# A change to a kernel

A Trainium2 kernel in Tile for eight cores. Each change is traced through the code before it is run; then its result is given, and at the end why.

## The inputs

From the reference program:

~~~python
kernel_name = 'mk_adj_ffn_d1_adj_r2_ac410e'
~~~

The reference program's inputs, by name, type and shape, before any split over the cores:

~~~text
x: bfloat16 [1354, 512]
adj: bfloat16 [1354, 1354]
L0_gnn_weight: bfloat16 [512, 512]
L0_gnn_bias: bfloat16 [512]
L0_ffn_norm_w: bfloat16 [512]
L0_ffn_w_macro: bfloat16 [4, 512]
L0_ffn_w_micro: bfloat16 [4, 2, 512]
L0_ffn_w1: bfloat16 [8, 1024, 512]
L0_ffn_w2: bfloat16 [8, 512, 1024]
~~~

## The kernel

This version passes the check below.

~~~python
import concourse.bass as bass
from concourse import mybir
BF = mybir.dt.bfloat16
F32 = mybir.dt.float32
ACT = mybir.ActivationFunctionType
OP = mybir.AluOpType
AX = mybir.AxisListType
ET = mybir.EngineType
G8 = [list(range(8))]
N, D, E, F = 1354, 512, 8, 1024
T, C = 85, 64
TP = 86
JT = [128] * 10 + [74]
EULER = 2.718281828459045
DA = 256
def input_shard_spec():
    return {}
def kernel(tc, ins, outs):
    nc = tc.nc
    PSUM = bass.MemoryType.PSUM
    with (
        tc.tile_pool(name="sb", bufs=1) as sb,
        tc.tile_pool(name="mm", bufs=4, space=PSUM) as pmm,
        tc.tile_pool(name="mp", bufs=2, space=PSUM) as pmp,
        tc.tile_pool(name="zt", bufs=2, space=PSUM) as pzt,
        tc.manual_schedule(engines={ET.PE, ET.DVE, ET.Activation, ET.Pool, ET.SP}),
    ):
        body(nc, tc, ins, outs, sb, pmm, pmp, pzt)
def body(nc, tc, ins, outs, sb, pmm, pmp, pzt):
    x, adj = ins["x"], ins["adj"]
    wg, bg = ins["L0_gnn_weight"], ins["L0_gnn_bias"]
    nw, wma, wmi = ins["L0_ffn_norm_w"], ins["L0_ffn_w_macro"], ins["L0_ffn_w_micro"]
    w1, w2 = ins["L0_ffn_w1"], ins["L0_ffn_w2"]
    out = outs[0]
    pe, dve, act, pool = nc.tensor, nc.vector, nc.scalar, nc.gpsimd
    def mm():
        return pmm.tile([128, 512], F32, name="mm", tag="mm")
    def tpt():
        return pmm.tile([128, 1024], BF, name="tpt", tag="mm")
    def mpt():
        return pmp.tile([128, 512], F32, name="mp", tag="mp")
    def ztt():
        return pzt.tile([128, 512], F32, name="zt", tag="zt")
    def mat(o, lhsT, rhs, start, stop):
        pe.matmul(o, lhsT=lhsT, rhs=rhs, start=start, stop=stop, skip_group_check=True)
    pact = act.partition_id()
    xa = sb.tile([128, 11, D], BF, name="xa")
    adjr = sb.tile([T, 2, N], BF, name="adjr")
    xo = sb.tile([T, 2, D], BF, name="xo")
    wgs = sb.tile([128, 4, D], BF, name="wgs")
    r13 = sb.tile([13, D], BF, name="r13")
    bgs = sb.tile([1, D], BF, name="bgs")
    w1n = sb.tile([128, 8, D], BF, name="w1n")
    w2n = sb.tile([128, 4, F], BF, name="w2n")
    for a, b in ((0, 2), (2, 4), (4, 6), (6, 8), (8, 10)):
        nc.sync.dma_start(out=xa[:, a:b, :], in_=x[a * 128 : b * 128, :].rearrange("(t p) d -> p t d", p=128))
    nc.sync.dma_start(out=xa[:74, 10, :], in_=x[1280:1354, :])
    rs_a = act.snap((pact * 1184) // 7)
    act.dma_start(out=adjr[:], in_=adj[bass.ds(rs_a, 170), :].rearrange("(p h) j -> p h j", h=2))
    act.dma_start(out=xo[:], in_=x[bass.ds(rs_a, 170), :].rearrange("(p h) d -> p h d", h=2))
    act.dma_start(out=wgs[:], in_=wg[:, :].rearrange("(k p) d -> p k d", p=128))
    ident = sb.tile([128, 128], BF, name="ident")
    pool.memset(ident[:], 0.0)
    pool.affine_select(out=ident[:], in_=ident[:], compare_op=OP.not_equal, fill=1.0, base=0,
                       pattern=[[-1, 128]], channel_multiplier=1)
    eps5 = sb.tile([128, 1], F32, name="eps5")
    pool.memset(eps5[:], 1e-5)
    pool.dma_start(out=r13[0:4, :], in_=wma[:, :])
    pool.dma_start(out=r13[4:12, :], in_=wmi[:, :, :].rearrange("g e d -> (g e) d"))
    pool.dma_start(out=r13[12:13, :], in_=nw[:].unsqueeze(0))
    pool.dma_start(out=bgs[:], in_=bg[:].unsqueeze(0))
    eps6 = sb.tile([128, 1], F32, name="eps6")
    pool.memset(eps6[:], 1e-6)
    ones = sb.tile([128, 170], BF, name="ones")
    pool.memset(ones[:], 1.0)
    omean = sb.tile([128, 128], BF, name="omean")
    pool.memset(omean[:], -1.0 / D)
    tri = sb.tile([T, T], BF, name="tri")
    pool.affine_select(out=tri[:], in_=ones[:T, :T], compare_op=OP.is_ge, fill=0.0, base=0,
                       pattern=[[1, T]], channel_multiplier=-1)
    iot = sb.tile([T, C], BF, name="iot")
    pool.iota(iot[:], pattern=[[1, C]], base=1, channel_multiplier=0, allow_small_or_imprecise_dtypes=True)
    tie = sb.tile([T, 4, 4], F32, name="tie")
    pool.memset(tie[:], 0.0)
    pool.affine_select(out=tie[:], in_=tie[:], compare_op=OP.is_gt, fill=1e-37, base=0,
                       pattern=[[1, 4], [-1, 4]], channel_multiplier=0)
    eul = sb.tile([T, 2, 8], F32, name="eul")
    pool.memset(eul[:], EULER)
    wx = [sb.tile([128, 4, 25], BF, name=f"wx{L}") for L in range(2)]
    pool.memset(wx[0][:, :, 12:13], -1.0 / D)
    pool.memset(wx[1][:, :, 12:13], 0.0)
    warm = sb.tile([128, 1], F32, name="warm")
    act.activation(warm[:], eps5[:], ACT.Sqrt)
    st = sb.tile([128, 11, 6], F32, name="st")
    mv = sb.tile([128, 11, 2], F32, name="mv")
    acc = sb.tile([128, 11, 2], F32, name="acc")
    junk = sb.tile([128, D], BF, name="junk")
    rst = sb.tile([128, 11], F32, name="rst")
    adjT = sb.tile([128, 11, 2, T], BF, name="adjT")
    adjS = sb.tile([128, 11, 2 * T], BF, name="adjS")
    def stats(j):
        P = JT[j]
        dve.bn_stats(st[:P, j, :], xa[:P, j, :])
        dve.bn_aggr(mv[:P, j, :], st[:P, j, :])
    def stats_act(j):
        P = JT[j]
        act.activation(junk[:P, :], xa[:P, j, :], ACT.Identity, accum_out=acc[:P, j, 0:1])
        act.activation(junk[:P, :], xa[:P, j, :], ACT.Square, accum_out=acc[:P, j, 1:2])
        pool.tensor_tensor(mv[:P, j, 0:1], acc[:P, j, 0:1], acc[:P, j, 0:1], OP.mult)
        pool.tensor_scalar(mv[:P, j, 0:1], mv[:P, j, 0:1], 1.0 / (D * D), None, OP.mult)
        pool.tensor_scalar(mv[:P, j, 1:2], acc[:P, j, 1:2], 1.0 / D, None, OP.mult)
        pool.tensor_tensor(mv[:P, j, 1:2], mv[:P, j, 1:2], mv[:P, j, 0:1], OP.subtract)
    def rstd(j0, j1):
        P = JT[j0]
        act.activation(rst[:P, j0:j1], mv[:P, j0:j1, 1], ACT.Sqrt, bias=eps5[:P, :])
        dve.reciprocal(rst[:P, j0:j1], rst[:P, j0:j1])
    def scale(eng, j):
        P = JT[j]
        eng.tensor_scalar(adjS[:P, j, :], adjT[:P, j].rearrange("p h t -> p (h t)"), rst[:P, j : j + 1], None, OP.mult)
    def adj_tr(a, b):
        t = tpt()
        P = JT[a]
        for j in range(a, b):
            for h in range(2):
                o = ((j - a) * 2 + h) * TP
                pe.transpose(t[:P, o : o + T], adjr[:, h, j * 128 : j * 128 + P], ident[:T, :T])
        act.copy(adjT[:P, a:b].rearrange("p j h t -> p (j h) t"),
                 t[:P, 0 : (b - a) * 2 * TP].rearrange("p (j t) -> p j t", t=TP)[:, :, 0:T])
    ax = [mm(), mm()]
    def ax_mm(j):
        P = JT[j]
        for k in range(4):
            mat(ax[k // 2][:, (k % 2) * 170 : (k % 2) * 170 + 170], xa[:P, j, k * 128 : (k + 1) * 128],
                adjS[:P, j], j == 0 and k % 2 == 0, j == 10)
    stats(0)
    stats_act(1)
    rstd(0, 1)
    rstd(1, 2)
    adj_tr(0, 4)
    scale(pool, 0)
    scale(pool, 1)
    stats(2)
    stats(3)
    rstd(2, 4)
    scale(pool, 2)
    scale(pool, 3)
    adj_tr(4, 8)
    for j in range(0, 4):
        ax_mm(j)
    stats(4)
    stats(5)
    rstd(4, 6)
    scale(pool, 4)
    scale(pool, 5)
    adj_tr(8, 10)
    adj_tr(10, 11)
    stats_act(7)
    for j in range(4, 6):
        ax_mm(j)
    stats(6)
    stats(8)
    rstd(6, 9)
    scale(dve, 6)
    scale(dve, 7)
    scale(dve, 8)
    for j in range(6, 9):
        ax_mm(j)
    wrT = sb.tile([128, 4, 13], F32, name="wrT")
    t = tpt()
    for k in range(4):
        pe.transpose(t[:, k * 14 : k * 14 + 13], r13[:, k * 128 : (k + 1) * 128], ident[:13, :13])
    wrf = sb.tile([128, 4, 12], F32, name="wrf")
    stats(9)
    stats(10)
    rstd(9, 10)
    rstd(10, 11)
    scale(dve, 9)
    scale(dve, 10)
    dve.tensor_copy(wrT[:], t[:, 0:56].rearrange("p (k c) -> p k c", c=14)[:, :, 0:13])
    dve.tensor_tensor(wrf[:], wrT[:, :, 0:12], wrT[:, :, 12:13].to_broadcast([128, 4, 12]), OP.mult)
    dve.tensor_copy(wx[1][:, :, 0:12], wrf[:])
    dve.tensor_tensor(wx[1][:, :, 13:25], wrf[:], wx[1][:, :, 0:12], OP.subtract)
    pw = nc.sync.snap(nc.sync.partition_id())
    nc.sync.dma_start(out=w1n[:], in_=w1[bass.ds(pw, 1), :, :].rearrange("o (t p) d -> p (o t) d", p=128))
    nc.sync.dma_start(out=w2n[:], in_=w2[bass.ds(pw, 1), :, :].rearrange("o (t p) f -> p (o t) f", p=128))
    xtp = [ztt(), ztt()]
    x1p = [mpt(), mpt()]
    for db in range(4):
        o = (db % 2) * 170
        mat(xtp[db // 2][:, o : o + 170], bgs[0:1, db * 128 : (db + 1) * 128], ones[0:1, 0:170], db % 2 == 0, False)
        for h in range(2):
            mat(xtp[db // 2][:, o + h * T : o + h * T + T], xo[:, h, db * 128 : (db + 1) * 128], ident[:T, :T], False, False)
    for h in range(2):
        mat(x1p[h][:T, :], ident[:T, :T], xo[:, h, :], True, False)
        mat(x1p[h][:T, :], ones[0:1, :T], bgs[:], False, False)
    for j in range(9, 11):
        ax_mm(j)
    wm = mm()
    for k in range(4):
        mat(wm[:, 0:25], omean[:], wx[1][:, k, :], k == 0, k == 3)
    wgc = sb.tile([128, 4, D], BF, name="wgc")
    wcm = mm()
    for k in range(4):
        mat(wcm[:], omean[:], wgs[:, k, :], k == 0, k == 3)
    axT = sb.tile([128, 4, 2 * T], BF, name="axT")
    act.copy(axT[:, 0:2, :].rearrange("p k t -> p (k t)"), ax[0][:, 0:340])
    dve.tensor_copy(axT[:, 2:4, :].rearrange("p k t -> p (k t)"), ax[1][:, 0:340])
    for k in range(4):
        dve.tensor_tensor(wgc[:, k, :], wgs[:, k, :], wcm[:], OP.add)
    for db in range(4):
        for k in range(4):
            mat(xtp[db // 2][:, (db % 2) * 170 : (db % 2) * 170 + 170], wgc[:, k, db * 128 : (db + 1) * 128], axT[:, k, :], False, k == 3)
    for k in range(4):
        mat(x1p[0][:T, :], axT[:, k, 0:T], wgc[:, k, :], False, k == 3)
    wms = sb.tile([128, 25], F32, name="wms")
    wc = sb.tile([128, 4, 12], F32, name="wc")
    act.copy(wms[:], wm[:, 0:25])
    pool.tensor_tensor(wms[:, 0:12], wms[:, 0:12], wms[:, 13:25], OP.add)
    pool.tensor_tensor(wc[:], wrf[:], wms[:, 0:12].unsqueeze(1).to_broadcast([128, 4, 12]), OP.add)
    pool.tensor_copy(wx[0][:, :, 0:12], wc[:])
    pool.tensor_tensor(wx[0][:, :, 13:25], wc[:], wx[0][:, :, 0:12], OP.subtract)
    w1T = sb.tile([128, 4, F], BF, name="w1T")
    w2T = sb.tile([128, 8, D], BF, name="w2T")
    def prep_w(i, eng):
        t = tpt()
        if i < 4:
            for f in range(8):
                pe.transpose(t[:, f * 128 : (f + 1) * 128], w1n[:, f, i * 128 : (i + 1) * 128], ident[:])
            dst = w1T[:, i, :]
        else:
            f0 = 2 * (i - 4)
            for f in range(2):
                for k in range(4):
                    pe.transpose(t[:, f * 512 + k * 128 : f * 512 + (k + 1) * 128],
                                 w2n[:, k, (f0 + f) * 128 : (f0 + f + 1) * 128], ident[:])
            dst = w2T[:, f0 : f0 + 2, :].rearrange("p f d -> p (f d)")
        if eng is act:
            act.copy(dst, t[:])
        else:
            eng.tensor_copy(dst, t[:])
    sel_st = [dict(), dict()]
    def evac_zT(L, zt):
        s = sel_st[L]
        s["zT"] = sb.tile([128, 4, 2 * T], BF, name=f"zT{L}")
        return s["zT"]
    def logits(L, lg, ks, first, last):
        zT = sel_st[L]["zT"]
        for h in range(2):
            for k in ks:
                mat(lg[:T, h * 32 : h * 32 + 25], zT[:, k, h * T : (h + 1) * T], wx[L][:, k, :],
                    first and h == 0 and k == ks[0], last and k == ks[-1])
    def select(L, lg):
        s = sel_st[L]
        lr = sb.tile([T, 2, 25], F32, name=f"lr{L}")
        ls = sb.tile([T, 2, 12], F32, name=f"ls{L}")
        df = sb.tile([T, 2, 4, 4], F32, name=f"df{L}")
        rank = sb.tile([T, 2, 4], F32, name=f"rank{L}")
        sel = sb.tile([T, 2, 4, 2], F32, name=f"sel{L}")
        mask = sb.tile([T, 2, 4, 2], BF, name=f"mask{L}")
        lgv = lg[:T, 0:64].rearrange("p (h c) -> p h c", h=2)
        dve.tensor_copy(lr[:], lgv[:, :, 0:25])
        dve.tensor_tensor(ls[:], lr[:, :, 0:12], lr[:, :, 13:25], OP.add)
        l = ls[:, :, 0:4]
        m = ls[:, :, 4:12].rearrange("p h (g e) -> p h g e", e=2)
        dve.tensor_tensor(df[:], l.unsqueeze(2).to_broadcast([T, 2, 4, 4]), l.unsqueeze(3).to_broadcast([T, 2, 4, 4]), OP.subtract)
        dve.tensor_tensor(sel[:, :, :, 0], m[:, :, :, 0], m[:, :, :, 1], OP.is_ge)
        dve.tensor_tensor(df[:], df[:], tie[:].unsqueeze(1).to_broadcast([T, 2, 4, 4]), OP.is_ge)
        dve.tensor_tensor(sel[:, :, :, 1], m[:, :, :, 0], m[:, :, :, 1], OP.is_lt)
        dve.tensor_reduce(rank[:], df[:], AX.X, OP.add)
        dve.scalar_tensor_tensor(mask[:], rank[:].unsqueeze(3).to_broadcast([T, 2, 4, 2]), 2.0, sel[:], OP.is_lt, OP.mult)
        mk = mask[:].rearrange("p h g e -> p h (g e)")
        cum = mm()
        mat(cum[:T, 0:8], tri[:], mk[:, 0, :], True, True)
        mat(cum[:T, 8:16], tri[:], mk[:, 1, :], True, False)
        mat(cum[:T, 8:16], ones[:T, :T], mk[:, 0, :], False, True)
        pos = sb.tile([T, 2, 8], BF, name=f"pos{L}")
        S = sb.tile([T, 2, 4, 8, 16], BF, name=f"S{L}")
        dve.tensor_tensor(pos[:], cum[:T, 0:16].rearrange("p (h e) -> p h e", h=2), mk, OP.mult)
        s.update(lr=lr, ls=ls, l=l, m=m, rank=rank, sel=sel, pos=pos, S=S)
    def onehot(L, h):
        s = sel_st[L]
        dve.tensor_tensor(s["S"][:, h], s["pos"][:, h, :].unsqueeze(1).unsqueeze(3).to_broadcast([T, 4, 8, 16]),
                          iot[:].rearrange("p (s c) -> p s c", c=16).unsqueeze(2).to_broadcast([T, 4, 8, 16]), OP.is_equal)
    def dispatch(L, zn, during):
        s = sel_st[L]
        S = s["S"]
        cp = [mm() for k in range(4)]
        comp = [sb.tile([128, 8, 2, 4, 16], BF, name=f"comp{L}{i}") for i in range(2)]
        recv = [sb.tile([128, 8, 2, C], BF, name=f"recv{L}{i}") for i in range(2)]
        with tc.collective(replica_groups=G8, shared_outs=[recv[0][:], recv[1][:]], sems=2) as cc:
            for k in range(4):
                mat(cp[k][:], zn[0][:, k * 128 : (k + 1) * 128], S[:, 0].rearrange("p s e c -> p (s e c)"), True, False)
            for k in range(4):
                mat(cp[k][:], zn[1][:, k * 128 : (k + 1) * 128], S[:, 1].rearrange("p s e c -> p (s e c)"), False, True)
            n = [0, 0]
            for i in range(2):
                for kk in range(2):
                    k = 2 * i + kk
                    src = cp[k][:].rearrange("p (s e c) -> p e s c", s=4, e=8)
                    nws = wrT[:, k, 12:13]
                    if kk:
                        dve.tensor_scalar(comp[i][:, :, kk], src, nws, None, OP.mult)
                    else:
                        act.activation(comp[i][:, :, kk], src, ACT.Identity, scale=nws)
                n[i] = cc.remote_dma_broadcast_einops(recv[i][:].rearrange("p r k c -> p r (k c)"),
                                                      comp[i][:].rearrange("p e k s c -> p e (k s c)"),
                                                      remote_sem=cc.sems[i], rearrange="R p S f -> S p R f")
            for i in range(2):
                cc.wait_inc(cc.sems[i], n[i], acquire=[recv[i][:]])
            during()
        return recv
    def weights(L, r):
        s = sel_st[L]
        l, m, rank, sel, S = s["l"], s["m"], s["rank"], s["sel"], s["S"]
        mx = sb.tile([T, 2], F32, name=f"mx{L}")
        ex = sb.tile([T, 2, 4], F32, name=f"ex{L}")
        sm = sb.tile([T, 2], F32, name=f"sm{L}")
        um = sb.tile([T, 2, 4], F32, name=f"um{L}")
        ue = sb.tile([T, 2, 4, 2], F32, name=f"ue{L}")
        cw = sb.tile([T, 2, 8], F32, name=f"cw{L}")
        ud = sb.tile([T, 2, 4], F32, name=f"ud{L}")
        rb = lambda n: r.unsqueeze(2).to_broadcast([T, 2, n])
        dve.tensor_reduce(mx[:], l, AX.X, OP.max)
        dve.tensor_reduce(um[:], m, AX.X, OP.max)
        dve.tensor_tensor(ex[:], l, mx[:].unsqueeze(2).to_broadcast([T, 2, 4]), OP.subtract)
        dve.tensor_tensor(ue[:], m, um[:].unsqueeze(3).to_broadcast([T, 2, 4, 2]), OP.subtract)
        dve.tensor_tensor(ex[:], ex[:], rb(4), OP.mult)
        dve.tensor_tensor(ue[:], ue[:], r.unsqueeze(2).unsqueeze(3).to_broadcast([T, 2, 4, 2]), OP.mult)
        pool.tensor_tensor(ex[:], eul[:, :, 0:4], ex[:], OP.pow)
        pool.tensor_tensor(ue[:].rearrange("p h g e -> p h (g e)"), eul[:], ue[:].rearrange("p h g e -> p h (g e)"), OP.pow)
        dve.tensor_reduce(sm[:], ex[:], AX.X, OP.add)
        dve.reciprocal(sm[:], sm[:])
        dve.tensor_tensor(ex[:], ex[:], sm[:].unsqueeze(2).to_broadcast([T, 2, 4]), OP.mult)
        dve.scalar_tensor_tensor(ex[:], rank[:], 2.0, ex[:], OP.is_lt, OP.mult)
        dve.tensor_reduce(sm[:], ex[:], AX.X, OP.add)
        dve.tensor_scalar(sm[:], sm[:], 1e-9, None, OP.add)
        dve.reciprocal(sm[:], sm[:])
        dve.tensor_tensor(ex[:], ex[:], sm[:].unsqueeze(2).to_broadcast([T, 2, 4]), OP.mult)
        dve.tensor_reduce(um[:], ue[:], AX.X, OP.add)
        dve.reciprocal(um[:], um[:])
        dve.tensor_scalar(ud[:], um[:], 1e-9, None, OP.add)
        dve.reciprocal(ud[:], ud[:])
        dve.tensor_tensor(um[:], um[:], ud[:], OP.mult)
        dve.tensor_tensor(ex[:], ex[:], um[:], OP.mult)
        dve.tensor_tensor(cw[:].rearrange("p h (g e) -> p h g e", e=2), ex[:].unsqueeze(3).to_broadcast([T, 2, 4, 2]), sel[:], OP.mult)
        Sw = sb.tile([T, 2, 4, 8, 16], BF, name=f"Sw{L}")
        for h in range(2):
            dve.tensor_tensor(Sw[:, h], S[:, h], cw[:, h, :].unsqueeze(1).unsqueeze(3).to_broadcast([T, 4, 8, 16]), OP.mult)
        s["Sw"] = Sw
    def make_P(L):
        s = sel_st[L]
        Pm = sb.tile([128, 4, 2, T], BF, name=f"Pm{L}")
        t = tpt()
        for ss in range(4):
            for h in range(2):
                o = (ss * 2 + h) * TP
                pe.transpose(t[:, o : o + T], s["Sw"][:, h, ss].rearrange("p e c -> p (e c)"), ident[:T, :T])
        dve.tensor_copy(Pm[:].rearrange("p s h t -> p (s h) t"), t[:, 0 : 8 * TP].rearrange("p (j t) -> p j t", t=TP)[:, :, 0:T])
        s["Pm"] = Pm
    def mlp_h(L, recv, mid):
        hT = sb.tile([128, 8, 4, 8, 16], BF, name=f"hT{L}")
        NB = 4
        def half(f, i, hp):
            for kk in range(2):
                k = 2 * i + kk
                mat(hp[:], w1T[:, k, f * 128 : (f + 1) * 128], recv[i][:, :, kk, :], k == 0, k == 3)
        def evac(f, hp):
            act.activation(hT[:, f].rearrange("p s r c -> p r s c"), hp[:].rearrange("p (r s c) -> p r s c", r=8, s=4), ACT.Silu)
        hps = [mm() for f in range(NB)]
        for f in range(NB):
            half(f, 0, hps[f])
        for f in range(NB):
            half(f, 1, hps[f])
            evac(f, hps[f])
        for f in range(NB, 8):
            hp = mm()
            half(f, 0, hp)
            half(f, 1, hp)
            evac(f, hp)
            if f == 6:
                mid()
        return hT
    def mlp_y(L, hT):
        yr = [sb.tile([128, 4, w], BF, name=f"yr{L}{i}") for i, w in enumerate((DA, D - DA))]
        ys = [sb.tile([128, 4, w], BF, name=f"ys{L}{i}") for i, w in enumerate((DA, D - DA))]
        with tc.collective(replica_groups=G8, shared_outs=[yr[0][:], yr[1][:]], sems=2) as cc:
            n = [0, 0]
            for i, (c0, c1) in enumerate(((0, DA), (DA, D))):
                for s in range(4):
                    yp = mm()
                    for f in range(8):
                        mat(yp[:, 0 : c1 - c0], hT[:, f, s].rearrange("p r c -> p (r c)"), w2T[:, f, c0:c1], f == 0, f == 7)
                    if s % 2:
                        dve.tensor_copy(ys[i][:, s, :], yp[:, 0 : c1 - c0])
                    else:
                        act.copy(ys[i][:, s, :], yp[:, 0 : c1 - c0])
                n[i] = cc.remote_dma_broadcast_einops(yr[i][:], ys[i][:], remote_sem=cc.sems[i], rearrange="R (S c) s d -> S (R c) s d")
            for i in range(2):
                cc.wait_inc(cc.sems[i], n[i], acquire=[yr[i][:]])
        return yr
    zT = evac_zT(0, xtp)
    act.copy(zT[:, 0:2, :].rearrange("p k t -> p (k t)"), xtp[0][:, 0:340])
    dve.tensor_copy(zT[:, 2:4, :].rearrange("p k t -> p (k t)"), xtp[1][:, 0:340])
    lg = mm()
    logits(0, lg, range(4), True, True)
    for k in range(4):
        mat(x1p[1][:T, :], axT[:, k, T : 2 * T], wgc[:, k, :], False, k == 3)
    select(0, lg)
    nm = sel_st[0]["lr"][:, :, 12]
    ss = sb.tile([T, 2], F32, name="ss0")
    rq = sb.tile([T, 2, 2], F32, name="rq")
    nmr = sb.tile([T, 2, 2], F32, name="nmr")
    for h in range(2):
        act.activation(junk[:T, :], x1p[h][:T, :], ACT.Square, bias=nm[:, h : h + 1], accum_out=ss[:, h : h + 1])
    prep_w(0, act)
    onehot(0, 0)
    dve.tensor_scalar(ss[:], ss[:], 1.0 / D, None, OP.mult)
    dve.tensor_scalar(rq[:, 0, :], ss[:], 1e-5, None, OP.add)
    dve.scalar_tensor_tensor(rq[:, 1, :], rq[:, 0, :], 1e-6, ss[:], OP.mult, OP.add)
    act.activation(rq[:], rq[:], ACT.Sqrt)
    onehot(0, 1)
    dve.reciprocal(rq[:], rq[:])
    dve.tensor_tensor(nmr[:], rq[:], nm.unsqueeze(1).to_broadcast([T, 2, 2]), OP.mult)
    rs1, rr = rq[:, 0, :], rq[:, 1, :]
    zn = [sb.tile([T, D], BF, name=f"zn0{h}") for h in range(2)]
    act.activation(zn[0][:], x1p[0][:T, :], ACT.Identity, bias=nmr[:, 1, 0:1], scale=rr[:, 0:1])
    dve.tensor_scalar(zn[1][:], x1p[1][:T, :], rr[:, 1:2], nmr[:, 1, 1:2], OP.mult, OP.add)
    zh = sb.tile([T, 2, D], BF, name="zh")
    x1s = sb.tile([T, 2, D], F32, name="x1s")
    mp, ztp = [], []
    def during0():
        act.activation(zh[:, 0, :], x1p[0][:T, :], ACT.Identity, bias=nmr[:, 0, 0:1], scale=rs1[:, 0:1])
        dve.tensor_scalar(zh[:, 1, :], x1p[1][:T, :], rs1[:, 1:2], nmr[:, 0, 1:2], OP.mult, OP.add)
        for i in range(1, 4):
            prep_w(i, act if i % 2 else dve)
        act.copy(x1s[:, 0, :], x1p[0][:T, :])
        dve.tensor_copy(x1s[:, 1, :], x1p[1][:T, :])
        for i in range(4, 8):
            prep_w(i, dve if i % 2 else act)
        mp.extend([mpt(), mpt()])
        ztp.extend([ztt(), ztt()])
        for h in range(2):
            mat(mp[h][:T, :], ident[:T, :T], zh[:, h, :], True, False)
        for db in range(4):
            for h in range(2):
                o = (db % 2) * 170 + h * T
                mat(ztp[db // 2][:, o : o + T], zh[:, h, db * 128 : (db + 1) * 128], ident[:T, :T], db % 2 == 0 and h == 0, False)
    recv = dispatch(0, zn, during0)
    weights(0, rr)
    hT = mlp_h(0, recv, lambda: make_P(0))
    act.activation(warm[:], eps5[:], ACT.Sqrt)
    yr = mlp_y(0, hT)
    Pm = sel_st[0]["Pm"]
    zT = evac_zT(1, ztp)
    ss1 = sb.tile([T, 2, 2], F32, name="ss1")
    lg = mm()
    r1 = sb.tile([T, 2], F32, name="r1")
    def mixT(i):
        for db in (0, 1) if i == 0 else (2, 3):
            o = (db % 2) * 170
            for s in range(4):
                mat(ztp[db // 2][:, o : o + 170], yr[i][:, s, (db % 2) * 128 : (db % 2 + 1) * 128],
                    Pm[:, s].rearrange("p h t -> p (h t)"), False, s == 3)
    def mix(i, h):
        c0, c1 = ((0, DA), (DA, D))[i]
        for s in range(4):
            mat(mp[h][:T, c0:c1], Pm[:, s, h, :], yr[i][:, s, :], False, s == 3)
        act.activation(junk[:T, c0:c1], mp[h][:T, c0:c1], ACT.Square, accum_out=ss1[:, h, i : i + 1])
    mixT(0)
    act.copy(zT[:, 0:2, :].rearrange("p k t -> p (k t)"), ztp[0][:, 0:340])
    mix(0, 0)
    mix(0, 1)
    logits(1, lg, range(0, 2), True, False)
    mixT(1)
    act.copy(zT[:, 2, :], ztp[1][:, 0:170])
    dve.tensor_copy(zT[:, 3, :], ztp[1][:, 170:340])
    mix(1, 0)
    logits(1, lg, range(2, 4), False, True)
    mix(1, 1)
    select(1, lg)
    onehot(1, 0)
    dve.tensor_reduce(r1[:], ss1[:], AX.X, OP.add)
    act.activation(r1[:], r1[:], ACT.Sqrt, scale=1.0 / D, bias=eps6[:T, :])
    onehot(1, 1)
    dve.reciprocal(r1[:], r1[:])
    zn = [sb.tile([T, D], BF, name=f"zn1{h}") for h in range(2)]
    act.activation(zn[0][:], mp[0][:T, :], ACT.Identity, scale=r1[:, 0:1])
    dve.tensor_scalar(zn[1][:], mp[1][:T, :], r1[:, 1:2], None, OP.mult)
    xz = sb.tile([T, 2, D], F32, name="xz")
    def during1():
        act.activation(warm[:], eps5[:], ACT.Silu)
        for h in range(2):
            dve.tensor_tensor(xz[:, h, :], mp[h][:T, :], x1s[:, h, :], OP.add)
    recv = dispatch(1, zn, during1)
    weights(1, r1[:])
    hT = mlp_h(1, recv, lambda: make_P(1))
    yr = mlp_y(1, hT)
    Pm = sel_st[1]["Pm"]
    dst = out[0:1183, :].rearrange("(b t) d -> b t d", b=7)
    for i, (c0, c1) in enumerate(((0, DA), (DA, D))):
        w = c1 - c0
        ob = sb.tile([T, 2, w], BF, name=f"ob{i}")
        og = sb.tile([T, 8, 2, w], BF, name=f"og{i}")
        with tc.collective(replica_groups=G8, shared_outs=[og[:]], sems=1) as cc:
            for h in range(2):
                mo = mpt()
                for s in range(4):
                    mat(mo[:T, 0:w], Pm[:, s, h, :], yr[i][:, s, :], s == 0, s == 3)
                dve.tensor_tensor(ob[:, h, :], mo[:T, 0:w], xz[:, h, c0:c1], OP.add)
            n = cc.remote_dma_broadcast_einops(og[:], ob[:], remote_sem=cc.sems[0], repeat="R p h d -> S p R h d")
            cc.wait_inc(cc.sems[0], n, acquire=[og[:]])
        for h in range(2):
            (nc.sync if h == 0 else act).dma_start(out=dst[:, 0:168, c0:c1].rearrange("b (p h) d -> h p b d", h=2)[h], in_=og[0:84, 0:7, h, :])
        nc.sync.dma_start(out=out[1184:1354, c0:c1].rearrange("(p h) d -> p h d", h=2), in_=og[:, 7])
        act.dma_start(out=dst[:, 168:169, c0:c1].rearrange("b t d -> t b d"), in_=og[84:85, 0:7, 0, :])
        nc.sync.dma_start(out=out[1183:1184, c0:c1], in_=og[84:85, 6, 1, :])
~~~

## The check

Each version is built for the chip and then run in the instruction-level simulator with its race detector on. The run must end, and the outputs must be finite and agree with the reference within bounds. A version can fail by a data race, a semaphore race, a deadlock, NaN or inf, wrong values, a read of memory that it has not written, or a refusal by the build. The simulator fills memory that was never written with NaN and refuses most reads of bytes that still belong to an earlier tile. Tile gives a tile its slot at its first write; tiles of one tag take their slots in the order in which the code first writes them, while other ready work may be reordered; a deadlock over slots is found when the kernel is built.

## Change 1, to the kernel above

~~~diff
--- before.py
+++ after.py
@@ -52,13 +52,23 @@
     bgs = sb.tile([1, D], BF, name="bgs")
     w1n = sb.tile([128, 8, D], BF, name="w1n")
     w2n = sb.tile([128, 4, F], BF, name="w2n")
-    for a, b in ((0, 2), (2, 4), (4, 6), (6, 8), (8, 10)):
-        nc.sync.dma_start(out=xa[:, a:b, :], in_=x[a * 128 : b * 128, :].rearrange("(t p) d -> p t d", p=128))
+    def load_x(eng, a, b):
+        eng.dma_start(out=xa[:, a:b, :], in_=x[a * 128 : b * 128, :].rearrange("(t p) d -> p t d", p=128))
+    load_x(nc.sync, 0, 2)
+    load_x(nc.sync, 2, 4)
+    pw = nc.sync.snap(nc.sync.partition_id())
+    load_x(nc.sync, 8, 10)
     nc.sync.dma_start(out=xa[:74, 10, :], in_=x[1280:1354, :])
+    nc.sync.dma_start(out=wgs[:], in_=wg[:, :].rearrange("(k p) d -> p k d", p=128))
+    nc.sync.dma_start(out=w1n[:], in_=w1[bass.ds(pw, 1), :, :].rearrange("o (t p) d -> p (o t) d", p=128))
+    nc.sync.dma_start(out=w2n[:], in_=w2[bass.ds(pw, 1), :, :].rearrange("o (t p) f -> p (o t) f", p=128))
     rs_a = act.snap((pact * 1184) // 7)
     act.dma_start(out=adjr[:], in_=adj[bass.ds(rs_a, 170), :].rearrange("(p h) j -> p h j", h=2))
+    load_x(act, 4, 6)
+    load_x(act, 6, 8)
     act.dma_start(out=xo[:], in_=x[bass.ds(rs_a, 170), :].rearrange("(p h) d -> p h d", h=2))
-    act.dma_start(out=wgs[:], in_=wg[:, :].rearrange("(k p) d -> p k d", p=128))
+    zero = sb.tile([128, D], BF, name="zero")
+    dve.memset(zero[:], 0.0)
     ident = sb.tile([128, 128], BF, name="ident")
     pool.memset(ident[:], 0.0)
     pool.affine_select(out=ident[:], in_=ident[:], compare_op=OP.not_equal, fill=1.0, base=0,
@@ -91,6 +101,10 @@
     pool.memset(wx[1][:, :, 12:13], 0.0)
     warm = sb.tile([128, 1], F32, name="warm")
     act.activation(warm[:], eps5[:], ACT.Sqrt)
+    def pe_warm(n):
+        w = ztt()
+        for i in range(n):
+            mat(w[:], zero[:, 0:128], zero[:], True, True)
     st = sb.tile([128, 11, 6], F32, name="st")
     mv = sb.tile([128, 11, 2], F32, name="mv")
     acc = sb.tile([128, 11, 2], F32, name="acc")
@@ -110,13 +124,16 @@
         pool.tensor_scalar(mv[:P, j, 0:1], mv[:P, j, 0:1], 1.0 / (D * D), None, OP.mult)
         pool.tensor_scalar(mv[:P, j, 1:2], acc[:P, j, 1:2], 1.0 / D, None, OP.mult)
         pool.tensor_tensor(mv[:P, j, 1:2], mv[:P, j, 1:2], mv[:P, j, 0:1], OP.subtract)
-    def rstd(j0, j1):
+    def sqrt(j0, j1):
         P = JT[j0]
         act.activation(rst[:P, j0:j1], mv[:P, j0:j1, 1], ACT.Sqrt, bias=eps5[:P, :])
+    def recip(j0, j1):
+        P = JT[j0]
         dve.reciprocal(rst[:P, j0:j1], rst[:P, j0:j1])
-    def scale(eng, j):
-        P = JT[j]
-        eng.tensor_scalar(adjS[:P, j, :], adjT[:P, j].rearrange("p h t -> p (h t)"), rst[:P, j : j + 1], None, OP.mult)
+    def scale(eng, *js):
+        for j in js:
+            P = JT[j]
+            eng.tensor_scalar(adjS[:P, j, :], adjT[:P, j].rearrange("p h t -> p (h t)"), rst[:P, j : j + 1], None, OP.mult)
     def adj_tr(a, b):
         t = tpt()
         P = JT[a]
@@ -127,113 +144,114 @@
         act.copy(adjT[:P, a:b].rearrange("p j h t -> p (j h) t"),
                  t[:P, 0 : (b - a) * 2 * TP].rearrange("p (j t) -> p j t", t=TP)[:, :, 0:T])
     ax = [mm(), mm()]
-    def ax_mm(j):
-        P = JT[j]
-        for k in range(4):
-            mat(ax[k // 2][:, (k % 2) * 170 : (k % 2) * 170 + 170], xa[:P, j, k * 128 : (k + 1) * 128],
-                adjS[:P, j], j == 0 and k % 2 == 0, j == 10)
+    def ax_mm(*js):
+        for j in js:
+            P = JT[j]
+            for k in range(4):
+                mat(ax[k // 2][:, (k % 2) * 170 : (k % 2) * 170 + 170], xa[:P, j, k * 128 : (k + 1) * 128],
+                    adjS[:P, j], j == 0 and k % 2 == 0, j == 10)
+    pe_warm(10)
     stats(0)
-    stats_act(1)
-    rstd(0, 1)
-    rstd(1, 2)
+    stats(1)
+    stats(2)
+    stats_act(3)
+    sqrt(0, 3)
+    recip(0, 3)
     adj_tr(0, 4)
-    scale(pool, 0)
-    scale(pool, 1)
-    stats(2)
-    stats(3)
-    rstd(2, 4)
-    scale(pool, 2)
+    sqrt(3, 4)
+    scale(pool, 0, 1, 2)
+    stats(4)
+    recip(3, 4)
     scale(pool, 3)
     adj_tr(4, 8)
-    for j in range(0, 4):
-        ax_mm(j)
-    stats(4)
     stats(5)
-    rstd(4, 6)
-    scale(pool, 4)
-    scale(pool, 5)
+    sqrt(4, 6)
     adj_tr(8, 10)
     adj_tr(10, 11)
-    stats_act(7)
-    for j in range(4, 6):
-        ax_mm(j)
+    ax_mm(0, 1, 2, 3)
+    stats(8)
+    recip(4, 6)
+    scale(pool, 4, 5)
+    sqrt(8, 9)
+    stats_act(9)
     stats(6)
-    stats(8)
-    rstd(6, 9)
-    scale(dve, 6)
-    scale(dve, 7)
-    scale(dve, 8)
-    for j in range(6, 9):
-        ax_mm(j)
+    recip(8, 9)
+    scale(pool, 8)
+    ax_mm(4, 5, 8)
     wrT = sb.tile([128, 4, 13], F32, name="wrT")
     t = tpt()
     for k in range(4):
         pe.transpose(t[:, k * 14 : k * 14 + 13], r13[:, k * 128 : (k + 1) * 128], ident[:13, :13])
     wrf = sb.tile([128, 4, 12], F32, name="wrf")
-    stats(9)
+    stats(7)
+    sqrt(9, 10)
+    sqrt(6, 8)
+    dve.tensor_copy(wrT[:], t[:, 0:56].rearrange("p (k c) -> p k c", c=14)[:, :, 0:13])
+    recip(9, 10)
+    scale(pool, 9)
     stats(10)
-    rstd(9, 10)
-    rstd(10, 11)
-    scale(dve, 9)
-    scale(dve, 10)
-    dve.tensor_copy(wrT[:], t[:, 0:56].rearrange("p (k c) -> p k c", c=14)[:, :, 0:13])
-    dve.tensor_tensor(wrf[:], wrT[:, :, 0:12], wrT[:, :, 12:13].to_broadcast([128, 4, 12]), OP.mult)
-    dve.tensor_copy(wx[1][:, :, 0:12], wrf[:])
-    dve.tensor_tensor(wx[1][:, :, 13:25], wrf[:], wx[1][:, :, 0:12], OP.subtract)
-    pw = nc.sync.snap(nc.sync.partition_id())
-    nc.sync.dma_start(out=w1n[:], in_=w1[bass.ds(pw, 1), :, :].rearrange("o (t p) d -> p (o t) d", p=128))
-    nc.sync.dma_start(out=w2n[:], in_=w2[bass.ds(pw, 1), :, :].rearrange("o (t p) f -> p (o t) f", p=128))
+    sqrt(10, 11)
+    recip(6, 8)
+    scale(dve, 6, 7)
     xtp = [ztt(), ztt()]
-    x1p = [mpt(), mpt()]
     for db in range(4):
         o = (db % 2) * 170
         mat(xtp[db // 2][:, o : o + 170], bgs[0:1, db * 128 : (db + 1) * 128], ones[0:1, 0:170], db % 2 == 0, False)
         for h in range(2):
             mat(xtp[db // 2][:, o + h * T : o + h * T + T], xo[:, h, db * 128 : (db + 1) * 128], ident[:T, :T], False, False)
-    for h in range(2):
-        mat(x1p[h][:T, :], ident[:T, :T], xo[:, h, :], True, False)
-        mat(x1p[h][:T, :], ones[0:1, :T], bgs[:], False, False)
-    for j in range(9, 11):
-        ax_mm(j)
+    ax_mm(9, 6, 7)
+    recip(10, 11)
+    scale(dve, 10)
+    ax_mm(10)
+    pool.tensor_tensor(wrf[:], wrT[:, :, 0:12], wrT[:, :, 12:13].to_broadcast([128, 4, 12]), OP.mult)
+    pool.tensor_copy(wx[1][:, :, 0:12], wrf[:])
+    pool.tensor_tensor(wx[1][:, :, 13:25], wrf[:], wx[1][:, :, 0:12], OP.subtract)
+    wcm = mm()
+    for k in range(4):
+        mat(wcm[0:1, :], omean[:, 0:1], wgs[:, k, :], k == 0, k == 3)
     wm = mm()
     for k in range(4):
         mat(wm[:, 0:25], omean[:], wx[1][:, k, :], k == 0, k == 3)
-    wgc = sb.tile([128, 4, D], BF, name="wgc")
-    wcm = mm()
-    for k in range(4):
-        mat(wcm[:], omean[:], wgs[:, k, :], k == 0, k == 3)
     axT = sb.tile([128, 4, 2 * T], BF, name="axT")
     act.copy(axT[:, 0:2, :].rearrange("p k t -> p (k t)"), ax[0][:, 0:340])
     dve.tensor_copy(axT[:, 2:4, :].rearrange("p k t -> p (k t)"), ax[1][:, 0:340])
+    wcs = sb.tile([1, D], BF, name="wcs")
+    act.copy(wcs[:], wcm[0:1, :])
+    cm = mm()
     for k in range(4):
-        dve.tensor_tensor(wgc[:, k, :], wgs[:, k, :], wcm[:], OP.add)
-    for db in range(4):
-        for k in range(4):
-            mat(xtp[db // 2][:, (db % 2) * 170 : (db % 2) * 170 + 170], wgc[:, k, db * 128 : (db + 1) * 128], axT[:, k, :], False, k == 3)
-    for k in range(4):
-        mat(x1p[0][:T, :], axT[:, k, 0:T], wgc[:, k, :], False, k == 3)
+        mat(cm[0:1, 0:170], ones[:, 0:1], axT[:, k, :], k == 0, k == 3)
     wms = sb.tile([128, 25], F32, name="wms")
     wc = sb.tile([128, 4, 12], F32, name="wc")
-    act.copy(wms[:], wm[:, 0:25])
+    dve.tensor_copy(wms[:], wm[:, 0:25])
+    cs = sb.tile([1, 2 * T], BF, name="cs")
+    dve.tensor_copy(cs[:], cm[0:1, 0:170])
     pool.tensor_tensor(wms[:, 0:12], wms[:, 0:12], wms[:, 13:25], OP.add)
     pool.tensor_tensor(wc[:], wrf[:], wms[:, 0:12].unsqueeze(1).to_broadcast([128, 4, 12]), OP.add)
     pool.tensor_copy(wx[0][:, :, 0:12], wc[:])
     pool.tensor_tensor(wx[0][:, :, 13:25], wc[:], wx[0][:, :, 0:12], OP.subtract)
+    for db in range(4):
+        o = (db % 2) * 170
+        for k in range(4):
+            mat(xtp[db // 2][:, o : o + 170], wgs[:, k, db * 128 : (db + 1) * 128], axT[:, k, :], False, False)
+        if db % 2:
+            for d2 in (db - 1, db):
+                o = (d2 % 2) * 170
+                mat(xtp[db // 2][:, o : o + 170], wcs[0:1, d2 * 128 : (d2 + 1) * 128], cs[:], False, True)
     w1T = sb.tile([128, 4, F], BF, name="w1T")
     w2T = sb.tile([128, 8, D], BF, name="w2T")
-    def prep_w(i, eng):
-        t = tpt()
+    def w_tr(i, t):
         if i < 4:
             for f in range(8):
                 pe.transpose(t[:, f * 128 : (f + 1) * 128], w1n[:, f, i * 128 : (i + 1) * 128], ident[:])
-            dst = w1T[:, i, :]
         else:
             f0 = 2 * (i - 4)
             for f in range(2):
                 for k in range(4):
                     pe.transpose(t[:, f * 512 + k * 128 : f * 512 + (k + 1) * 128],
                                  w2n[:, k, (f0 + f) * 128 : (f0 + f + 1) * 128], ident[:])
-            dst = w2T[:, f0 : f0 + 2, :].rearrange("p f d -> p (f d)")
+    def w_out(i, t, eng):
+        f0 = 2 * (i - 4)
+        dst = w1T[:, i, :] if i < 4 else w2T[:, f0 : f0 + 2, :].rearrange("p f d -> p (f d)")
         if eng is act:
             act.copy(dst, t[:])
         else:
@@ -249,17 +267,17 @@
             for k in ks:
                 mat(lg[:T, h * 32 : h * 32 + 25], zT[:, k, h * T : (h + 1) * T], wx[L][:, k, :],
                     first and h == 0 and k == ks[0], last and k == ks[-1])
-    def select(L, lg):
+    def select(L, lg, between, after):
         s = sel_st[L]
-        lr = sb.tile([T, 2, 25], F32, name=f"lr{L}")
         ls = sb.tile([T, 2, 12], F32, name=f"ls{L}")
         df = sb.tile([T, 2, 4, 4], F32, name=f"df{L}")
         rank = sb.tile([T, 2, 4], F32, name=f"rank{L}")
         sel = sb.tile([T, 2, 4, 2], F32, name=f"sel{L}")
         mask = sb.tile([T, 2, 4, 2], BF, name=f"mask{L}")
         lgv = lg[:T, 0:64].rearrange("p (h c) -> p h c", h=2)
-        dve.tensor_copy(lr[:], lgv[:, :, 0:25])
-        dve.tensor_tensor(ls[:], lr[:, :, 0:12], lr[:, :, 13:25], OP.add)
+        lo = s["lo"] = sb.tile([T, 2, 13], F32, name=f"lo{L}")
+        dve.tensor_copy(lo[:], lgv[:, :, 12:25])
+        dve.tensor_tensor(ls[:], lgv[:, :, 0:12], lo[:, :, 1:13], OP.add)
         l = ls[:, :, 0:4]
         m = ls[:, :, 4:12].rearrange("p h (g e) -> p h g e", e=2)
         dve.tensor_tensor(df[:], l.unsqueeze(2).to_broadcast([T, 2, 4, 4]), l.unsqueeze(3).to_broadcast([T, 2, 4, 4]), OP.subtract)
@@ -269,18 +287,21 @@
         dve.tensor_reduce(rank[:], df[:], AX.X, OP.add)
         dve.scalar_tensor_tensor(mask[:], rank[:].unsqueeze(3).to_broadcast([T, 2, 4, 2]), 2.0, sel[:], OP.is_lt, OP.mult)
         mk = mask[:].rearrange("p h g e -> p h (g e)")
+        between()
         cum = mm()
         mat(cum[:T, 0:8], tri[:], mk[:, 0, :], True, True)
         mat(cum[:T, 8:16], tri[:], mk[:, 1, :], True, False)
         mat(cum[:T, 8:16], ones[:T, :T], mk[:, 0, :], False, True)
         pos = sb.tile([T, 2, 8], BF, name=f"pos{L}")
         S = sb.tile([T, 2, 4, 8, 16], BF, name=f"S{L}")
+        after()
         dve.tensor_tensor(pos[:], cum[:T, 0:16].rearrange("p (h e) -> p h e", h=2), mk, OP.mult)
-        s.update(lr=lr, ls=ls, l=l, m=m, rank=rank, sel=sel, pos=pos, S=S)
-    def onehot(L, h):
+        s.update(ls=ls, l=l, m=m, rank=rank, sel=sel, pos=pos, S=S)
+    def onehot(L, h, eng=dve, s0=0, s1=4):
         s = sel_st[L]
-        dve.tensor_tensor(s["S"][:, h], s["pos"][:, h, :].unsqueeze(1).unsqueeze(3).to_broadcast([T, 4, 8, 16]),
-                          iot[:].rearrange("p (s c) -> p s c", c=16).unsqueeze(2).to_broadcast([T, 4, 8, 16]), OP.is_equal)
+        sh = [T, s1 - s0, 8, 16]
+        eng.tensor_tensor(s["S"][:, h, s0:s1], s["pos"][:, h, :].unsqueeze(1).unsqueeze(3).to_broadcast(sh),
+                          iot[:].rearrange("p (s c) -> p s c", c=16)[:, s0:s1].unsqueeze(2).to_broadcast(sh), OP.is_equal)
     def dispatch(L, zn, during):
         s = sel_st[L]
         S = s["S"]
@@ -400,43 +421,59 @@
         return yr
     zT = evac_zT(0, xtp)
     act.copy(zT[:, 0:2, :].rearrange("p k t -> p (k t)"), xtp[0][:, 0:340])
-    dve.tensor_copy(zT[:, 2:4, :].rearrange("p k t -> p (k t)"), xtp[1][:, 0:340])
+    act.copy(zT[:, 2, :], xtp[1][:, 0:170])
+    dve.tensor_copy(zT[:, 3, :], xtp[1][:, 170:340])
+    x1p = pmp.tile([128, 1024], BF, name="x1p", tag="mp")
     lg = mm()
-    logits(0, lg, range(4), True, True)
-    for k in range(4):
-        mat(x1p[1][:T, :], axT[:, k, T : 2 * T], wgc[:, k, :], False, k == 3)
-    select(0, lg)
-    nm = sel_st[0]["lr"][:, :, 12]
+    for k in (0, 1, 2, 3):
+        if k == 3:
+            logits(0, lg, range(4), True, True)
+        for h in range(2):
+            pe.transpose(x1p[:T, h * D + k * 128 : h * D + (k + 1) * 128], zT[:, k, h * T : (h + 1) * T], ident[:])
+    wt = [tpt(), pzt.tile([128, 1024], BF, name="wt1", tag="zt"), pzt.tile([128, 1024], BF, name="wt2", tag="zt"),
+          pmp.tile([128, 1024], BF, name="wt3", tag="mp")]
+    x1s = sb.tile([T, 2, D], BF, name="x1s")
     ss = sb.tile([T, 2], F32, name="ss0")
+    m2 = sb.tile([T, 2], F32, name="m20")
     rq = sb.tile([T, 2, 2], F32, name="rq")
     nmr = sb.tile([T, 2, 2], F32, name="nmr")
     for h in range(2):
-        act.activation(junk[:T, :], x1p[h][:T, :], ACT.Square, bias=nm[:, h : h + 1], accum_out=ss[:, h : h + 1])
-    prep_w(0, act)
+        act.activation(junk[:T, :], x1p[:T, h * D : (h + 1) * D], ACT.Square, accum_out=ss[:, h : h + 1])
+    act.copy(x1s[:].rearrange("p h d -> p (h d)"), x1p[:T, :])
+    def between0():
+        w_tr(0, wt[0])
+        w_out(0, wt[0], act)
+    def after0():
+        nm = sel_st[0]["lo"][:, :, 0]
+        dve.tensor_tensor(m2[:], nm, nm, OP.mult)
+        dve.scalar_tensor_tensor(ss[:], ss[:], 1.0 / D, m2[:], OP.mult, OP.subtract)
+        dve.tensor_scalar(rq[:, 0, :], ss[:], 1e-5, None, OP.add)
+        dve.scalar_tensor_tensor(rq[:, 1, :], rq[:, 0, :], 1e-6, ss[:], OP.mult, OP.add)
+        act.activation(rq[:], rq[:], ACT.Sqrt)
+        for i in range(1, 4):
+            w_tr(i, wt[i])
+    select(0, lg, between0, after0)
+    onehot(0, 1, pool, 2, 4)
+    dve.reciprocal(rq[:], rq[:])
+    dve.tensor_tensor(nmr[:], rq[:], sel_st[0]["lo"][:, :, 0].unsqueeze(1).to_broadcast([T, 2, 2]), OP.mult)
     onehot(0, 0)
-    dve.tensor_scalar(ss[:], ss[:], 1.0 / D, None, OP.mult)
-    dve.tensor_scalar(rq[:, 0, :], ss[:], 1e-5, None, OP.add)
-    dve.scalar_tensor_tensor(rq[:, 1, :], rq[:, 0, :], 1e-6, ss[:], OP.mult, OP.add)
-    act.activation(rq[:], rq[:], ACT.Sqrt)
-    onehot(0, 1)
-    dve.reciprocal(rq[:], rq[:])
-    dve.tensor_tensor(nmr[:], rq[:], nm.unsqueeze(1).to_broadcast([T, 2, 2]), OP.mult)
+    onehot(0, 1, dve, 0, 2)
     rs1, rr = rq[:, 0, :], rq[:, 1, :]
     zn = [sb.tile([T, D], BF, name=f"zn0{h}") for h in range(2)]
-    act.activation(zn[0][:], x1p[0][:T, :], ACT.Identity, bias=nmr[:, 1, 0:1], scale=rr[:, 0:1])
-    dve.tensor_scalar(zn[1][:], x1p[1][:T, :], rr[:, 1:2], nmr[:, 1, 1:2], OP.mult, OP.add)
+    act.activation(zn[0][:], x1s[:, 0, :], ACT.Identity, bias=nmr[:, 1, 0:1], scale=rr[:, 0:1])
+    dve.tensor_scalar(zn[1][:], x1s[:, 1, :], rr[:, 1:2], nmr[:, 1, 1:2], OP.mult, OP.add)
+    w_out(1, wt[1], act)
+    w_out(2, wt[2], dve)
+    w_out(3, wt[3], dve)
     zh = sb.tile([T, 2, D], BF, name="zh")
-    x1s = sb.tile([T, 2, D], F32, name="x1s")
     mp, ztp = [], []
     def during0():
-        act.activation(zh[:, 0, :], x1p[0][:T, :], ACT.Identity, bias=nmr[:, 0, 0:1], scale=rs1[:, 0:1])
-        dve.tensor_scalar(zh[:, 1, :], x1p[1][:T, :], rs1[:, 1:2], nmr[:, 0, 1:2], OP.mult, OP.add)
-        for i in range(1, 4):
-            prep_w(i, act if i % 2 else dve)
-        act.copy(x1s[:, 0, :], x1p[0][:T, :])
-        dve.tensor_copy(x1s[:, 1, :], x1p[1][:T, :])
         for i in range(4, 8):
-            prep_w(i, dve if i % 2 else act)
+            t = pzt.tile([128, 1024], BF, name=f"wt{i}", tag="zt")
+            w_tr(i, t)
+            w_out(i, t, dve if i % 2 == 0 else act)
+        act.activation(zh[:, 0, :], x1s[:, 0, :], ACT.Identity, bias=nmr[:, 0, 0:1], scale=rs1[:, 0:1])
+        dve.tensor_scalar(zh[:, 1, :], x1s[:, 1, :], rs1[:, 1:2], nmr[:, 0, 1:2], OP.mult, OP.add)
         mp.extend([mpt(), mpt()])
         ztp.extend([ztt(), ztt()])
         for h in range(2):
@@ -477,18 +514,24 @@
     mix(1, 0)
     logits(1, lg, range(2, 4), False, True)
     mix(1, 1)
-    select(1, lg)
+    zn = [sb.tile([T, D], BF, name=f"zn1{h}") for h in range(2)]
+    def between1():
+        pe_warm(4)
+        dve.tensor_reduce(r1[:], ss1[:], AX.X, OP.add)
+        act.activation(r1[:], r1[:], ACT.Sqrt, scale=1.0 / D, bias=eps6[:T, :])
+    def after1():
+        dve.reciprocal(r1[:], r1[:])
+        for h in range(2):
+            act.activation(zn[h][:], mp[h][:T, :], ACT.Identity, scale=r1[:, h : h + 1])
+    select(1, lg, between1, after1)
+    onehot(1, 1, pool, 2, 4)
     onehot(1, 0)
-    dve.tensor_reduce(r1[:], ss1[:], AX.X, OP.add)
-    act.activation(r1[:], r1[:], ACT.Sqrt, scale=1.0 / D, bias=eps6[:T, :])
-    onehot(1, 1)
-    dve.reciprocal(r1[:], r1[:])
-    zn = [sb.tile([T, D], BF, name=f"zn1{h}") for h in range(2)]
-    act.activation(zn[0][:], mp[0][:T, :], ACT.Identity, scale=r1[:, 0:1])
-    dve.tensor_scalar(zn[1][:], mp[1][:T, :], r1[:, 1:2], None, OP.mult)
+    onehot(1, 1, dve, 0, 2)
+    pe_warm(5)
     xz = sb.tile([T, 2, D], F32, name="xz")
     def during1():
         act.activation(warm[:], eps5[:], ACT.Silu)
+        pe_warm(8)
         for h in range(2):
             dve.tensor_tensor(xz[:, h, :], mp[h][:T, :], x1s[:, h, :], OP.add)
     recv = dispatch(1, zn, during1)
~~~

### Trace

1. The diff in order.
- Loads: `xa` is split over the SP and ACT queues; `wgs`, `w1n`, `w2n` move to SP early; `pw` is taken earlier; new `zero` [128,512] bf16.
- `pe_warm(n)`: tag zt, n matmuls of zeros.
- `rstd` becomes `sqrt` and `recip`; `scale` and `ax_mm` take several j; the whole stats, transpose and ax order changes.
- `wrf` and `wx[1]` move to Pool. `wgc` goes; `wcm` becomes a row, with `wcs`, `cm`, `cs` and a rank-1 term into `xtp`.
- `prep_w` becomes `w_tr` and `w_out`. `select` gains `between` and `after`, and `lr` becomes `lo`. `onehot` gains an engine and a range of s.
- `x1p` becomes one bf16 tile of tag mp, made by transposing `zT`; `x1s` becomes bf16; variance is E[x²] − m².
- `during0`: `wt4..7` in tag zt. Layer 1: `between1`, `after1`, warm matmuls.

2. Does every j still get stats, root, reciprocal, scale and one matmul group? DVE stats cover 0, 1, 2, 4, 5, 8, 6, 7, 10; `stats_act` covers 3 and 9. Roots are (0,3), (3,4), (4,6), (8,9), (9,10), (6,8), (10,11). Reciprocals cover the same ranges, each later in the text than its root. Scales are 0,1,2 / 3 / 4,5 / 8 / 9 on Pool and 6,7 / 10 on DVE. `ax_mm` runs 0–3, then 4,5,8, then 9,6,7, then 10. The start is at j = 0, k = 0 and 2, the stop at j = 10, issued last. All eleven are present once. The 74-row tile stands alone in `sqrt(10, 11)`, so no unwritten partitions are read.

3. Can these engines wait in a ring? ACT runs `stats_act(3)`, `sqrt(0,3)`, the copy of `adj_tr(0,4)`, `sqrt(3,4)`. The last needs Pool's mv arithmetic for 3, which Pool has before `scale(pool, 0, 1, 2)`. Pool's scales need `recip(0,3)` and the adjT copy, both earlier. Then `sqrt(4,6)` needs DVE stats 4 and 5, which follow only `recip(0,3)` and `recip(3,4)`. `sqrt(9,10)` needs Pool's arithmetic for 9, behind `scale(pool, 4, 5)`, which needs `recip(4,6)` and the second adjT copy. Each edge points to something earlier in the text, so no ring forms.

4. Tag mm, four slots. First writes: adj(0,4), adj(4,8), adj(8,10), adj(10,11), `ax[0]`, `ax[1]`, r13's `t`, `wcm`, `wm`, `cm`, `lg`, `wt[0]`, `cum`, four `cp`. The ax tiles are made early but first written in `ax_mm(0, 1, 2, 3)`, after all four transposes, and need ACT copies that do not depend on ax. `t` and `wcm` take the other two adj slots; `wm` follows `t`, which `dve.tensor_copy(wrT[:]` frees.

`cm` needs `wcm` or an ax tile freed: `act.copy(wcs[:], wcm[0:1, :])` and the axT copies depend only on matmuls ahead of `cm`. `lg` finds `ax[1]` or `wm` freed. The four `cp` need `cm`, `lg`, `wt[0]`, `cum` freed; the last reads are the `cs` copy, the `ls` add, `w_out(0, ...)` and the `pos` product, all before `dispatch`. Closed.

5. Tag zt, two slots: warm, `xtp[0]`, `xtp[1]`, `wt[1]`, `wt[2]`, `wt4..7`, `ztp[0]`, `ztp[1]`, then the layer 1 warm tiles. `xtp[1]` reuses the warm bank, PE after PE. `wt[1]` and `wt[2]` are written in `after0`, after the three zT copies are issued. `wt4` needs `w_out(1, wt[1], act)`, `wt5` needs `w_out(2, wt[2], dve)`, both before `dispatch`; `wt6` and `wt7` follow the outputs of 4 and 5. `ztp` is last read by the zT copies in the mix, ahead of `pe_warm(4)`. The warm tile has no reader, so only its matmuls hold it.

6. Tag mp, two slots: `x1p`, `wt3`, `mp[0]`, `mp[1]`, then `mo`. `x1p` is [128,1024] bf16, 2 KiB, one bank. Its readers are two Squares and the copy to `x1s`; `wt3`'s reader is `w_out(3, wt[3], dve)`. All precede `during0`. `mp` ends at the `xz` add.

7. Is the transposed x1 whole and legal? Input `zT[:, k, h*85:(h+1)*85]` is [128,85], identity [128,128], output [85,128] at h·512 + k·128. k = 0..3 and h = 0, 1 cover columns 0 to 1023. The output dtype equals the input's. The PSUM page of the Trainium skill says a 2-byte transpose never accumulates, clears the bank's bits and writes aligned pairs; runs here are 128 long at even starts, and `x1p` has its bank alone. The interleaved logits go to `lg`.

8. Does the rank-1 form equal the old centred weight? Old: axᵀ(W − 1·mean). New: axᵀW plus cs·wcs, with `wcs` = −column mean through `omean[:, 0:1]` and `cs` the sum of ax over all 512 features through `ones[:, 0:1]`. Shapes are [1,512] and [1,170]; the K = 1 product is [128,170]. Rounding to bf16 touches only a small term. Flags: the start is only at db = 0 and 2 with bgs, in `db % 2 == 0`; that clears the bank, so db = 1's bgs overwrites and later products add. Both halves of a bank end with a stop.

9. Do `lo` and the variance keep the old meaning? `lo` is columns 12..24, so `lo[:, :, 0]` is column 12, minus the mean, and `lo[:, :, 1:13]` is 13..24. `ls` adds PSUM 0..11 to SBUF, one PSUM input. `s["lo"]` is set before `after()`. Then ss/D − m² is the old centred mean square, in fp32. The sign in `nmr` is kept. No reader of `lr` remains.

10. The split one-hot: h = 1, s 2..3 on Pool, s 0..1 on DVE, h = 0 on DVE; the three pieces fill S without overlap. Shapes are [85,2,8,16] from pos [85,1,8,1] and iot [85,2,1,16]. All operands are SBUF, so the ban on PSUM for GpSimd is kept. The skill does not list the compare for Pool explicitly, which leaves a little doubt. Pool's `wrf` and `wx[1]` also read SBUF only.

11. Layer 1: `between1` reduces `ss1`, whose four parts come from `mix`, issued before `select(1, ...)`. `after1` inverts `r1` ahead of the two zn activations and reads `zn` after its reassignment. The PE order is warm, `cum`, warm, cp; DVE's `pos` waits for `cum`. In `during1` the eight warm matmuls follow the cp matmuls and touch no live bank.

12. Precision: `x1s` is now bf16, as zT was, so the residual and zn gain one bf16 rounding; routing logits still use zT. SBUF loses `wgc` (4 KiB) and 2 KiB of x1s and gains `zero`, 1 KiB, plus small rows.

13. Weighing: no slot ring, unwritten read or bank sharing was found. The riskiest new access is the reuse of the zt and mp banks that `wt[1..3]` and `x1p` take; the zT copies, the readers of `x1p` and the `w_out` lines close it. Residual doubt lies in the bf16 x1 and the Pool compare. The forecast is a pass.

Verdict before the run: it passes the check (chance of passing: 83 in 100).

### Result

The version was refused by the build.

~~~text
AssertionError: tensor_tensor on nc.gpsimd: is_equal with in0 dt.bfloat16, in1 dt.bfloat16 and out dt.bfloat16 has no Pool-engine datapath: with a floating-point out the Pool engine runs only pow, or add, subtract and mult on floating-point inputs (neuron-cc: NCC_IBIR766 "the Pool engine only supports pow/add/subtract/mult for float TensorTensor", or NCC_IXCG966 / NCC_IXCG083 when in0 is a 32- or 64-bit integer); use nc.vector.tensor_tensor
~~~

## Why change 1 failed

Another version passed the same check. Against the failing version:

~~~diff
--- before.py
+++ after.py
@@ -453,11 +453,10 @@
         for i in range(1, 4):
             w_tr(i, wt[i])
     select(0, lg, between0, after0)
-    onehot(0, 1, pool, 2, 4)
     dve.reciprocal(rq[:], rq[:])
     dve.tensor_tensor(nmr[:], rq[:], sel_st[0]["lo"][:, :, 0].unsqueeze(1).to_broadcast([T, 2, 2]), OP.mult)
     onehot(0, 0)
-    onehot(0, 1, dve, 0, 2)
+    onehot(0, 1)
     rs1, rr = rq[:, 0, :], rq[:, 1, :]
     zn = [sb.tile([T, D], BF, name=f"zn0{h}") for h in range(2)]
     act.activation(zn[0][:], x1s[:, 0, :], ACT.Identity, bias=nmr[:, 1, 0:1], scale=rr[:, 0:1])
@@ -524,9 +523,8 @@
         for h in range(2):
             act.activation(zn[h][:], mp[h][:T, :], ACT.Identity, scale=r1[:, h : h + 1])
     select(1, lg, between1, after1)
-    onehot(1, 1, pool, 2, 4)
     onehot(1, 0)
-    onehot(1, 1, dve, 0, 2)
+    onehot(1, 1)
     pe_warm(5)
     xz = sb.tile([T, 2, D], F32, name="xz")
     def during1():
~~~

The change gave `onehot` an engine argument and called it with Pool: `onehot(0, 1, pool, 2, 4)` and `onehot(1, 1, pool, 2, 4)`. Inside, `eng.tensor_tensor(s["S"][:, h, s0:s1], ... OP.is_equal)` then becomes a Pool compare. `S` and `pos` are declared `BF` in `select`, and `iot` is `BF` as well, so in0, in1 and out are all bf16, exactly the three dtypes in the message.

The deciding rule comes from the message: with a floating-point output, Pool's `tensor_tensor` runs only pow, or add, subtract and mult on floating-point inputs. `is_equal` is none of these, so the builder asserts. The layer 0 call comes first in the code, so it is likely the one reported; the layer 1 call has the same operand types.

The repair deletes both Pool calls and lets `onehot(0, 1)` and `onehot(1, 1)` take the defaults `eng=dve, s0=0, s1=4`, so the Vector engine does the whole h = 1 half. That cures the fault: every slice of `S` is still written, by an engine on which the passing kernel already ran this compare. There `onehot` had no engine argument and always called `dve.tensor_tensor`.

On a chip. The build refuses this version, so no program exists and nothing reaches a chip.

The trace in hindsight. Step 10 reached the right line and let it go. It checked coverage, shapes and the ban on PSUM, then left "The skill does not list the compare for Pool explicitly, which leaves a little doubt", and step 13 forecast a pass over that doubt. In effect it let an operation legal on DVE count as legal on Pool once its operands sat in SBUF. Step 13 also misplaced the risk: it named the reuse of the zt and mp banks as the riskiest new access, while the fault lay in the Pool compare.

The printed passing kernel gave a hint: every Pool `tensor_tensor` there uses `OP.mult`, `OP.subtract`, `OP.add` or `OP.pow`, while each `is_ge`, `is_lt` and `is_equal` `tensor_tensor` runs on `dve`. The `compare_op=` uses on Pool belong to `affine_select`, a different instruction. That pattern marks the compare as the one new Pool operation in the change, though the rule itself stands in the message. Pool's `wrf` and `wx[1]` work uses mult, a copy and subtract, so that part of step 10 holds.

The slot counts for mm, zt and mp agree with the repaired version, which keeps those lines and passed.

To carry over. When a change moves a `tensor_tensor` from the Vector engine to Pool, check the operation together with its dtypes: with a floating-point output Pool takes only pow, or add, subtract and mult on floating-point inputs, so an `is_equal` on bf16 is refused.
